# Statistics pass moved to a four-slot ring with its own load semaphores

A Trainium2 kernel in raw Bass, reviewed for correctness before it was run.

## The reference

~~~python
import numpy as np
import jax
import jax.numpy as jnp
def _softmax(x, axis=-1):
    return jax.nn.softmax(x, axis=axis)
def _gelu(x):
    return jax.nn.gelu(x, approximate=True)
def _silu(x):
    return jax.nn.silu(x)
def _sigmoid(x):
    return jax.nn.sigmoid(x)
def _layernorm(x, axis=-1, eps=1e-5):
    m = jnp.mean(x, axis=axis, keepdims=True)
    v = jnp.var(x, axis=axis, keepdims=True)
    return (x - m) / jnp.sqrt(v + eps)
def _scatter_add(tgt, idx, src, axis=0):
    return tgt.at[idx].add(src)
def _segment_sum(src, seg, n):
    return jax.ops.segment_sum(src, seg, n)
kernel_name = 'mk_conv_preact_d1_conv_nchw64_bc1bca'
def setup_inputs(seed: int = 0):
    np.random.seed(seed)
    _w = jnp.asarray
    def _rec_inputs():
        import jax
        import jax.numpy as jnp
        _gk = jax.random.key(seed)
        x = -7.109e-05 + 0.9999 * jax.random.normal(jax.random.fold_in(_gk, 1), (16, 64, 256, 256), jnp.float32)
        return x
    x = _rec_inputs()
    def _L0_conv_setup():
        import jax, jax.numpy as jnp
        import numpy as np
        EPS = 1e-08
        QMAX = 127.0
        def _act_quant(x):
            xc = jnp.clip(x, -8.0, 8.0)
            s = jnp.maximum(jnp.max(jnp.abs(jax.lax.stop_gradient(xc))), EPS) / QMAX
            x_int = jnp.clip(jnp.round(xc / s), -QMAX, QMAX)
            return xc + jax.lax.stop_gradient(x_int * s - xc)
        def _weight_quant(w):
            s = jnp.maximum(jnp.mean(jnp.abs(w), axis=(1, 2, 3), keepdims=True), EPS)
            w_q = jnp.clip(jnp.round(w / s), -1.0, 1.0)
            return w + jax.lax.stop_gradient(w_q * s - w)
        key = jax.random.key(seed)
        k1, k2 = jax.random.split(key)
        x = jax.random.normal(k1, (16, 64, 256, 256), dtype=jnp.float32)
        w = jax.random.normal(k2, (64, 64, 1, 1), dtype=jnp.float32) * np.sqrt(2.0 / 64.0)
        return {'x': x, 'weight': w}
    _L0_conv_all = _L0_conv_setup()
    _L0_conv_in = {k: v for k, v in _L0_conv_all.items() if k in ('weight', )}
    del _L0_conv_all
    return {
        "x": x,
        "L0_conv_weight": _L0_conv_in["weight"],
    }
def reference(x, L0_conv_weight):
    import jax
    import jax.numpy as jnp
    def _L0_conv_ref(x, weight):
        import jax, jax.numpy as jnp
        import numpy as np
        EPS = 1e-08
        QMAX = 127.0
        def _act_quant(x):
            xc = jnp.clip(x, -8.0, 8.0)
            s = jnp.maximum(jnp.max(jnp.abs(jax.lax.stop_gradient(xc))), EPS) / QMAX
            x_int = jnp.clip(jnp.round(xc / s), -QMAX, QMAX)
            return xc + jax.lax.stop_gradient(x_int * s - xc)
        def _weight_quant(w):
            s = jnp.maximum(jnp.mean(jnp.abs(w), axis=(1, 2, 3), keepdims=True), EPS)
            w_q = jnp.clip(jnp.round(w / s), -1.0, 1.0)
            return w + jax.lax.stop_gradient(w_q * s - w)
        xq = _act_quant(x)
        wq = _weight_quant(weight)
        return jax.lax.conv_general_dilated(xq, wq, window_strides=(1, 1), padding=((0, 0), (0, 0)), lhs_dilation=(1, 1), rhs_dilation=(1, 1), dimension_numbers=('NCHW', 'OIHW', 'NCHW'), feature_group_count=1)
    def _gn(v, G=32, eps=1e-5):
        B_, C_, H_, W_ = v.shape
        g = v.reshape(B_, G, C_ // G, H_, W_)
        m = jnp.mean(g, axis=(2, 3, 4), keepdims=True)
        s = jnp.var(g, axis=(2, 3, 4), keepdims=True)
        return ((g - m) / jnp.sqrt(s + eps)).reshape(v.shape)
    def _ln_c(v, eps=1e-6):
        m = jnp.mean(v, axis=1, keepdims=True)
        s = jnp.var(v, axis=1, keepdims=True)
        return (v - m) / jnp.sqrt(s + eps)
    def _ln_t(v, eps=1e-5):
        m = jnp.mean(v, axis=-1, keepdims=True)
        s = jnp.var(v, axis=-1, keepdims=True)
        return (v - m) / jnp.sqrt(s + eps)
    def _to_tokens(v):
        B_, C_, H_, W_ = v.shape
        return v.reshape(B_, C_, H_ * W_).transpose(0, 2, 1)
    def _from_tokens(t, like):
        B_, C_, H_, W_ = like.shape
        return t.transpose(0, 2, 1).reshape(B_, C_, H_, W_)
    x = x + _L0_conv_ref(_gn(x), L0_conv_weight)
    return x
_drawn_inputs = setup_inputs
def setup_inputs(seed=0):
    import zlib
    import numpy as np
    out = dict(_drawn_inputs(seed))
    spreads = {}
    factors = {}
    for name, (base, spread) in spreads.items():
        noise = np.random.default_rng([zlib.crc32(name.encode()), seed]).standard_normal(out[name].shape)
        drawn = base * np.exp(spread * noise) if base else spread * noise
        out[name] = jnp.asarray(drawn.astype(out[name].dtype))
    for name, factor in factors.items():
        out[name] = (out[name] * factor).astype(out[name].dtype)
    return out
~~~

## The kernel before

This version passed the check below.

~~~python
from contextlib import ExitStack
import concourse.bass as bass
from concourse import mybir
ALU = mybir.AluOpType
ACT = mybir.ActivationFunctionType
AX_X = mybir.AxisListType.X
F32 = mybir.dt.float32
BF16 = mybir.dt.bfloat16
P = 128
COLS = 4096
SLOTS = 8
BANK = 512
HALF = COLS // 2
GROUPS_NORM = 32
GN_EPS = 1e-5
QUANT_EPS = 1e-8
QMAX = 127.0
CLIP = 8.0
ROUND = 1.5 * 2**23
RELOAD_LAG = 3
PAIRED = 1088
def preact_quant_conv_kernel(nc: bass.Bass, x: bass.AP, weight: bass.AP, out: bass.AP):
    B, C, H, W = x.shape
    PIX = H * W
    CO = weight.shape[0]
    assert CO == C and 2 * C == P and P % C == 0
    group_size = (C // GROUPS_NORM) * PIX
    GP = group_size // COLS
    GC = P // GP
    CHUNKS = B * C * PIX // (P * COLS)
    TURNS = CHUNKS // SLOTS
    TILES = B * C // P
    TC = PIX // COLS
    CH_G = C // GROUPS_NORM
    KC = P // (CH_G * GC)
    assert GP == 32 and GC == 4 and CHUNKS == TILES * KC == TILES * TC and TC % SLOTS == 0
    x_flat = x.rearrange("b c h w -> (b c h w)")
    x_groups = x_flat.rearrange("(k p f) -> k p f", p=P, f=COLS)
    x_rows = x_flat.rearrange("(t p c f) -> t c p f", t=TILES, p=P, f=COLS)
    out_rows = out.rearrange("b c h w -> (b c h w)").rearrange("(t p c f) -> t c p f", t=TILES, p=P, f=COLS)
    w_rows = weight.rearrange("o i a b -> o (i a b)")
    with ExitStack() as ctx:
        def sb(name, shape, dt=F32):
            return ctx.enter_context(nc.sbuf_tensor(name, shape, dt))
        def sem(name):
            return ctx.enter_context(nc.semaphore(name))
        ring = sb("ring", [P, SLOTS, COLS])
        levels = sb("levels", [P, 2, COLS])
        rounded = sb("rounded", [P, 2, COLS], BF16)
        clipped = sb("clipped", [P, 2, COLS], BF16)
        act_junk = [levels[:, 0, b * HALF:b * HALF + COLS - 2 * PAIRED] for b in range(2)]
        dve_junk = [levels[:, 1, b * HALF:b * HALF + PAIRED] for b in range(2)]
        act_sums = sb("act_sums", [P, SLOTS])
        dve_sums = sb("dve_sums", [P, SLOTS])
        group_stats = sb("group_stats", [P, 2, CHUNKS])
        square_sums = sb("square_sums", [P, CHUNKS])
        square_maxs = sb("square_maxs", [P, CHUNKS])
        var_eps = sb("var_eps", [P, CHUNKS])
        std = sb("std", [P, CHUNKS])
        work = sb("work", [P, 2, CHUNKS])
        largest = sb("largest", [P, 1])
        peak = sb("peak", [1, 2])
        amax = sb("amax", [P, 8])
        act_affine = sb("act_affine", [P, 2, TILES])
        tile_affine = sb("tile_affine", [P, TC // SLOTS, 2, 1])
        out_scale = sb("out_scale", [P, 1])
        w_wide = sb("w_wide", [P, P])
        w_small = sb("w_small", [P, 4])
        w_below = sb("w_below", [P, P])
        w_tern = sb("w_tern", [P, P], BF16)
        w_lhsT = sb("w_lhsT", [P, P], BF16)
        ident = sb("ident", [P, P])
        ident_bf = sb("ident_bf", [P, P], BF16)
        neg_mean_of = sb("neg_mean_of", [P, P])
        ones_row = sb("ones_row", [1, P])
        pick = clipped[:, :, :].rearrange("p b n -> p (b n)").bitcast(F32)[:, 0:KC * (P + GC * CH_G)]
        product = ctx.enter_context(nc.psum_tensor("product", [P, 2, HALF], F32))
        banks = product[:, :, :].rearrange("p h (b n) -> p (h b) n", n=BANK)
        means_ps = [banks[:, s, 0:1] for s in range(SLOTS)]
        w_ps = banks[:, SLOTS - 1, 0:P]
        var_ps = banks[:, 0, 0:CHUNKS]
        picked_ps = banks[:, 1, 0:2 * TILES].rearrange("p (s t) -> p s t", s=2)
        row_ps = banks[0:1, 2, 0:P]
        peak_ps = banks[:, 3, 0:1]
        w_cleared = sem("w_cleared")
        w_loaded = sem("w_loaded")
        zeroed = sem("zeroed")
        consts_ready = sem("consts_ready")
        w_tern_ready = sem("w_tern_ready")
        w_transposed = sem("w_transposed")
        w_lhsT_ready = sem("w_lhsT_ready")
        loaded = [sem(f"loaded{s}") for s in range(SLOTS)]
        act_summed = sem("act_summed")
        dve_summed = sem("dve_summed")
        mean_made = sem("mean_made")
        mean_kept = sem("mean_kept")
        squared = sem("squared")
        maxed = sem("maxed")
        var_made = sem("var_made")
        var_kept = sem("var_kept")
        std_guess = sem("std_guess")
        rstd_kept = sem("rstd_kept")
        picked = sem("picked")
        rows_maxed = sem("rows_maxed")
        row_turned = sem("row_turned")
        peak_kept = sem("peak_kept")
        peak_spread = sem("peak_spread")
        amax_guess = sem("amax_guess")
        quant_ready = sem("quant_ready")
        vec_step = sem("vec_step")
        tile_affine_set = sem("tile_affine_set")
        scaled = sem("scaled")
        round_done = sem("round_done")
        clip_done = sem("clip_done")
        multiplied = sem("multiplied")
        combined = sem("combined")
        stored = [sem(f"stored{s}") for s in range(SLOTS)]
        block = ctx.enter_context(nc.Block())
        @block.sync
        def _(sp):
            for s in range(SLOTS):
                sp.dma_start(ring[:, s, :], x_groups[s]).then_inc(loaded[s], 16)
            with sp.Fori(1, TURNS) as turn:
                for s in range(SLOTS):
                    sp.wait_ge(maxed, turn * SLOTS + (s - SLOTS + 1))
                    sp.dma_start(ring[:, s, :], x_groups[turn * SLOTS + s]).then_inc(loaded[s], 16)
            for s in range(SLOTS):
                sp.wait_ge(maxed, CHUNKS - SLOTS + s + 1)
                sp.dma_start(ring[:, s, :], x_rows[0, s]).then_inc(loaded[s], 16)
            def row_tile(t, first=False, last=False):
                for c in range(TC):
                    s = c % SLOTS
                    sp.wait_ge(combined, t * (2 * TC) + 2 * (c + 1))
                    sp.dma_start(out_rows[t, c], ring[:, s, :]).then_inc(stored[s], 16)
                    n = c - RELOAD_LAG + SLOTS
                    if (first and n < SLOTS) or (last and n >= TC):
                        continue
                    s = n % SLOTS
                    sp.wait_ge(stored[s], t * (16 * TC // SLOTS) + 16 * (n // SLOTS))
                    src = x_rows[t, n] if n < TC else x_rows[t + 1, n - TC]
                    sp.dma_start(ring[:, s, :], src).then_inc(loaded[s], 16)
            row_tile(0, first=True)
            with sp.Fori(1, TILES - 1) as t:
                row_tile(t)
            row_tile(TILES - 1, last=True)
            for s in range(SLOTS):
                sp.wait_ge(stored[s], 16 * CHUNKS // SLOTS)
        @block.gpsimd
        def _(pool):
            pool.memset(w_wide[:, :], 0.0).then_inc(w_cleared, 1)
            pool.memset(ident[:, :], 0.0).then_inc(zeroed, 1)
            pool.memset(ident_bf[:, :], 0.0).then_inc(zeroed, 1)
            pool.memset(pick, 0.0).then_inc(zeroed, 1)
            pool.wait_ge(zeroed, 3)
            for m in (ident, ident_bf):
                pool.affine_select(out=m[:, :], in_=m[:, :], compare_op=ALU.not_equal, fill=1.0, base=0,
                                   pattern=[[-1, P]], channel_multiplier=1).then_inc(consts_ready, 1)
            step = P + CH_G * GC
            spots = pick.rearrange("p (k n) -> p k n", n=step)[:, :, 0:CH_G * GC]
            spots = spots.rearrange("p k (j e) -> p k j e", e=CH_G)
            pool.affine_select(out=spots, in_=spots, compare_op=ALU.not_equal, fill=1.0, base=0,
                               pattern=[[0, KC], [-GP, GC], [0, CH_G]], channel_multiplier=1).then_inc(consts_ready, 1)
        CONSTS = 2 + 1 + 1 + GC
        @block.scalar
        def _(act):
            act.wait_ge(w_cleared, 1)
            for b in range(2):
                rows = slice(b * C, (b + 1) * C)
                act.dma_start(w_wide[rows, rows], w_rows).then_inc(w_loaded, 16)
            def row_sums(s, loads):
                act.wait_ge(loaded[s], loads)
                nc.scalar.activation(act_junk[s % 2], ring[:, s, 2 * PAIRED:COLS], ACT.Copy,
                                     accum_out=act_sums[:, s:s + 1]).then_inc(act_summed, 1)
            def squares(s, k):
                act.wait_ge(mean_kept, k + 1)
                nc.scalar.activation(ring[:, s, :], ring[:, s, :], ACT.Square,
                                     bias=group_stats[:, 0, bass.ds(k, 1)],
                                     accum_out=square_sums[:, bass.ds(k, 1)]).then_inc(squared, 1)
            row_sums(0, 16)
            def turn_of_ring(turn, last=False):
                for s in range(SLOTS):
                    if s + 1 < SLOTS:
                        row_sums(s + 1, turn * 16 + 16)
                    elif not last:
                        row_sums(0, turn * 16 + 32)
                    squares(s, turn * SLOTS + s)
            with act.Fori(0, TURNS - 1) as turn:
                turn_of_ring(turn)
            turn_of_ring(TURNS - 1, last=True)
            act.wait_ge(var_kept, 1)
            nc.scalar.activation(std[:, :], var_eps[:, :], ACT.Sqrt).then_inc(std_guess, 1)
            act.wait_ge(peak_spread, 1)
            nc.scalar.activation(amax[:, 0:1], peak_ps, ACT.Sqrt).then_inc(amax_guess, 1)
            act.wait_ge(quant_ready, 1)
            def row_tile(t, first=False):
                for c in range(TC):
                    h = c // SLOTS
                    if c % SLOTS == 0:
                        nc.scalar.activation(tile_affine[:, h, :, :], act_affine[:, :, bass.ds(t, 1)],
                                             ACT.Copy).then_inc(tile_affine_set, 1)
                        act.wait_ge(tile_affine_set, t * (TC // SLOTS) + (h + 1))
                    s = c % SLOTS
                    act.wait_ge(loaded[s], t * (16 * TC // SLOTS) + 16 * (TURNS + c // SLOTS + 1))
                    if not (first and c < 2):
                        act.wait_ge(round_done, t * TC + (c - 1))
                    nc.scalar.activation(levels[:, c % 2, :], ring[:, s, :], ACT.Identity,
                                         bias=tile_affine[:, h, 1, :],
                                         scale=tile_affine[:, h, 0, :]).then_inc(scaled, 1)
            row_tile(0, first=True)
            with act.Fori(1, TILES) as t:
                row_tile(t)
        @block.vector
        def _(dve):
            steps = [0]
            def then(instruction):
                steps[0] += 1
                instruction.then_inc(vec_step, 1)
                dve.wait_ge(vec_step, steps[0])
            nc.vector.memset(ones_row[:, :], 1.0).then_inc(consts_ready, 1)
            then(nc.vector.memset(neg_mean_of[:, :], 0.0))
            for g in range(GC):
                rows = slice(g * GP, (g + 1) * GP)
                nc.vector.memset(neg_mean_of[rows, rows], -1.0 / group_size).then_inc(consts_ready, 1)
            dve.wait_ge(w_loaded, 32)
            then(nc.vector.tensor_reduce(w_small[:, 0:1], w_wide[:, :], AX_X, ALU.add,
                                         apply_absolute_value=True))
            then(nc.vector.tensor_scalar(w_small[:, 1:2], w_small[:, 0:1], 1.0 / C, QUANT_EPS, ALU.mult, ALU.max))
            then(nc.vector.tensor_scalar(w_small[:, 2:3], w_small[:, 1:2], 0.5, None, ALU.mult))
            then(nc.vector.tensor_scalar(w_small[:, 3:4], w_small[:, 1:2], -0.5, None, ALU.mult))
            then(nc.vector.tensor_scalar(w_below[:, :], w_wide[:, :], w_small[:, 3:4], None, ALU.is_lt))
            nc.vector.scalar_tensor_tensor(w_tern[:, :], w_wide[:, :], w_small[:, 2:3], w_below[:, :],
                                           ALU.is_gt, ALU.subtract).then_inc(w_tern_ready, 1)
            dve.wait_ge(w_transposed, 1)
            nc.vector.tensor_copy(w_lhsT[:, :], w_ps).then_inc(w_lhsT_ready, 1)
            def row_sums(s, loads):
                dve.wait_ge(loaded[s], loads)
                nc.vector.scalar_tensor_tensor(dve_junk[s % 2], ring[:, s, 0:PAIRED], 0.0, ring[:, s, PAIRED:2 * PAIRED],
                                               ALU.add, ALU.add,
                                               accum_out=dve_sums[:, s:s + 1]).then_inc(dve_summed, 1)
            def keep_mean(s, k):
                dve.wait_ge(mean_made, k + 1)
                nc.vector.tensor_copy(group_stats[:, 0, bass.ds(k, 1)], means_ps[s]).then_inc(mean_kept, 1)
            def maxima(s, k):
                dve.wait_ge(squared, k + 1)
                nc.vector.tensor_reduce(square_maxs[:, bass.ds(k, 1)], ring[:, s, :], AX_X, ALU.max).then_inc(maxed, 1)
            row_sums(0, 16)
            row_sums(1, 16)
            keep_mean(0, 0)
            def turn_of_ring(turn, last=False):
                for s in range(SLOTS):
                    k = turn * SLOTS + s
                    if not (last and s + 2 >= SLOTS):
                        row_sums((s + 2) % SLOTS, turn * 16 + 16 * (1 + (s + 2) // SLOTS))
                    if not (last and s + 1 >= SLOTS):
                        keep_mean((s + 1) % SLOTS, k + 1)
                    maxima(s, k)
            with dve.Fori(0, TURNS - 1) as turn:
                turn_of_ring(turn)
            turn_of_ring(TURNS - 1, last=True)
            half_rstd = group_stats[:, 1, :]
            dve.wait_ge(var_made, 1)
            nc.vector.tensor_scalar(var_eps[:, :], var_ps, -1.0, GN_EPS, ALU.mult, ALU.add).then_inc(var_kept, 1)
            dve.wait_ge(std_guess, 1)
            then(nc.vector.reciprocal(work[:, 0, :], std[:, :]))
            then(nc.vector.tensor_tensor(work[:, 1, :], work[:, 0, :], var_eps[:, :], ALU.mult))
            then(nc.vector.tensor_tensor(work[:, 0, :], work[:, 1, :], std[:, :], ALU.add))
            nc.vector.reciprocal(half_rstd, work[:, 0, :]).then_inc(rstd_kept, 1)
            dve.wait_ge(rstd_kept, 1)
            then(nc.vector.tensor_tensor(work[:, 0, :], square_maxs[:, :], half_rstd, ALU.mult))
            then(nc.vector.tensor_tensor(work[:, 1, :], work[:, 0, :], half_rstd, ALU.mult))
            nc.vector.tensor_reduce(largest[:, :], work[:, 1, :], AX_X, ALU.max).then_inc(rows_maxed, 1)
            dve.wait_ge(row_turned, 1)
            then(nc.vector.tensor_reduce(peak[:, 0:1], row_ps, AX_X, ALU.max))
            then(nc.vector.tensor_scalar(peak[:, 0:1], peak[:, 0:1], 4.0, CLIP * CLIP, ALU.mult, ALU.min))
            nc.vector.tensor_scalar(peak[:, 1:2], peak[:, 0:1], QUANT_EPS * QUANT_EPS, None,
                                    ALU.max).then_inc(peak_kept, 1)
            dve.wait_ge(amax_guess, 1)
            then(nc.vector.reciprocal(amax[:, 1:2], amax[:, 0:1]))
            then(nc.vector.tensor_tensor(amax[:, 2:3], amax[:, 1:2], peak_ps, ALU.mult))
            then(nc.vector.tensor_tensor(amax[:, 3:4], amax[:, 2:3], amax[:, 0:1], ALU.add))
            then(nc.vector.reciprocal(amax[:, 4:5], amax[:, 3:4]))
            then(nc.vector.tensor_scalar(amax[:, 5:6], amax[:, 4:5], 4.0 * QMAX, None, ALU.mult))
            dve.wait_ge(picked, 1)
            then(nc.vector.tensor_scalar(act_affine[:, 0, :], picked_ps[:, 1, :], amax[:, 5:6], None, ALU.mult))
            then(nc.vector.tensor_tensor(act_affine[:, 1, :], act_affine[:, 0, :], picked_ps[:, 0, :], ALU.mult))
            nc.vector.tensor_scalar(out_scale[:, :], amax[:, 3:4], 0.5 / QMAX, w_small[:, 1:2],
                                    ALU.mult, ALU.mult).then_inc(quant_ready, 1)
            dve.wait_ge(quant_ready, 1)
            def quantise(b, k, first=False):
                dve.wait_ge(scaled, k + 1)
                nc.vector.tensor_scalar(rounded[:, b, :], levels[:, b, :], ROUND, -ROUND,
                                        ALU.add, ALU.add).then_inc(round_done, 1)
                dve.wait_ge(round_done, k + 1)
                if not first:
                    dve.wait_ge(multiplied, k * 2 - 2)
                nc.vector.tensor_scalar(clipped[:, b, :], rounded[:, b, :], QMAX, -QMAX,
                                        ALU.min, ALU.max).then_inc(clip_done, 1)
            def combine(s, k):
                for h in range(2):
                    cols = slice(h * HALF, (h + 1) * HALF)
                    dve.wait_ge(multiplied, k * 2 + h + 1)
                    nc.vector.scalar_tensor_tensor(ring[:, s, cols], product[:, h, :], out_scale[:, :],
                                                   ring[:, s, cols], ALU.mult, ALU.add).then_inc(combined, 1)
            quantise(0, 0, first=True)
            def row_tile(t, first=False, last=False):
                for c in range(TC):
                    k = t * TC + c
                    if not (last and c + 1 == TC):
                        quantise((c + 1) % 2, k + 1, first=first and c < 1)
                    combine(c % SLOTS, k)
            row_tile(0, first=True)
            with dve.Fori(1, TILES - 1) as t:
                row_tile(t)
            row_tile(TILES - 1, last=True)
        @block.tensor
        def _(pe):
            pe.wait_ge(consts_ready, CONSTS)
            pe.wait_ge(w_tern_ready, 1)
            pe.matmul(w_ps, w_tern[:, :], ident_bf[:, :], start=True, stop=True).then_inc(w_transposed, 1)
            def mean(s, k):
                out_col = means_ps[s]
                pe.wait_ge(act_summed, k + 1)
                pe.matmul(out_col, neg_mean_of[:, :], act_sums[:, s:s + 1], start=True, stop=False)
                pe.wait_ge(dve_summed, k + 1)
                pe.matmul(out_col, neg_mean_of[:, :], dve_sums[:, s:s + 1],
                          start=False, stop=True).then_inc(mean_made, 1)
            with pe.Fori(0, TURNS) as turn:
                for s in range(SLOTS):
                    mean(s, turn * SLOTS + s)
            pe.wait_ge(squared, CHUNKS)
            pe.matmul(var_ps, neg_mean_of[:, :], square_sums[:, :], start=True, stop=True).then_inc(var_made, 1)
            pe.wait_ge(rstd_kept, 1)
            stats = group_stats[:, :, :].rearrange("p s (t k) -> p s t k", k=KC)
            for k in range(KC):
                mm = pe.matmul(picked_ps, pick[:, k * P:(k + 1) * P], stats[:, :, :, k],
                               start=(k == 0), stop=(k == KC - 1))
            mm.then_inc(picked, 1)
            pe.wait_ge(rows_maxed, 1)
            pe.matmul(row_ps, largest[:, :], ident[:, :], start=True, stop=True).then_inc(row_turned, 1)
            pe.wait_ge(peak_kept, 1)
            pe.matmul(peak_ps, ones_row[:, :], peak[:, 1:2], start=True, stop=True).then_inc(peak_spread, 1)
            pe.wait_ge(w_lhsT_ready, 1)
            pe.wait_ge(quant_ready, 1)
            def row_tile(t, first=False):
                for c in range(TC):
                    k = t * TC + c
                    pe.wait_ge(clip_done, k + 1)
                    for h in range(2):
                        if not (first and c == 0):
                            pe.wait_ge(combined, k * 2 + (h - 1))
                        for n in range(HALF // BANK):
                            col = h * HALF + n * BANK
                            mm = pe.matmul(product[:, h, n * BANK:(n + 1) * BANK], w_lhsT[:, :],
                                           clipped[:, c % 2, col:col + BANK], start=True, stop=True)
                        mm.then_inc(multiplied, 1)
            row_tile(0, first=True)
            with pe.Fori(1, TILES) as t:
                row_tile(t)
_INS = ['x', 'L0_conv_weight']
_OUTS = [((16, 64, 256, 256), 'float32')]
def kernel(**inputs):
    import numpy as _np
    import concourse.bacc as _bacc
    from concourse import mybir as _mybir
    from concourse.bass_utils import run_bass_kernel_spmd as _run
    nc = _bacc.Bacc("TRN2", target_bir_lowering=False, num_devices=1)
    arrays, args = {}, []
    for name in _INS:
        a = _np.ascontiguousarray(inputs[name])
        arrays[f"in_{name}_dram"] = a
        args.append(nc.dram_tensor(f"in_{name}_dram", a.shape, _mybir.dt.from_np(a.dtype), kind="ExternalInput").ap())
    for i, (shape, dtype) in enumerate(_OUTS):
        dt = _mybir.dt.from_np(_np.dtype(dtype))
        args.append(nc.dram_tensor(f"out_{i}_dram", shape, dt, kind="ExternalOutput").ap())
    preact_quant_conv_kernel(nc, *args)
    r = _run(nc, [arrays], core_ids=[0])
    return r.results[0]["out_0_dram"]
~~~

## The change

The first pass, which gathers group means, square sums and maxima, now cycles through only `R1 = 4` of the eight ring slots. Its loads signal a new semaphore family, `grouped`. The second pass keeps all eight slots and is the only user of `loaded`, so its wait values count from zero instead of from the first pass's total. Trip counts, slot indices and lookahead arithmetic on the DMA, scalar, vector and tensor queues are rewritten in terms of `R1`.

~~~diff
--- before.py
+++ after.py
@@ -27,9 +27,10 @@
     group_size = (C // GROUPS_NORM) * PIX
     GP = group_size // COLS
     GC = P // GP
     CHUNKS = B * C * PIX // (P * COLS)
-    TURNS = CHUNKS // SLOTS
+    R1 = 4
+    TURNS = CHUNKS // R1
     TILES = B * C // P
     TC = PIX // COLS
     CH_G = C // GROUPS_NORM
     KC = P // (CH_G * GC)
@@ -89,8 +90,9 @@
         w_tern_ready = sem("w_tern_ready")
         w_transposed = sem("w_transposed")
         w_lhsT_ready = sem("w_lhsT_ready")
         loaded = [sem(f"loaded{s}") for s in range(SLOTS)]
+        grouped = [sem(f"grouped{s}") for s in range(R1)]
         act_summed = sem("act_summed")
         dve_summed = sem("dve_summed")
         mean_made = sem("mean_made")
         mean_kept = sem("mean_kept")
@@ -117,16 +119,16 @@
         stored = [sem(f"stored{s}") for s in range(SLOTS)]
         block = ctx.enter_context(nc.Block())
         @block.sync
         def _(sp):
+            for s in range(R1):
+                sp.dma_start(ring[:, s, :], x_groups[s]).then_inc(grouped[s], 16)
+            with sp.Fori(1, TURNS) as turn:
+                for s in range(R1):
+                    sp.wait_ge(maxed, turn * R1 + (s - R1 + 1))
+                    sp.dma_start(ring[:, s, :], x_groups[turn * R1 + s]).then_inc(grouped[s], 16)
             for s in range(SLOTS):
-                sp.dma_start(ring[:, s, :], x_groups[s]).then_inc(loaded[s], 16)
-            with sp.Fori(1, TURNS) as turn:
-                for s in range(SLOTS):
-                    sp.wait_ge(maxed, turn * SLOTS + (s - SLOTS + 1))
-                    sp.dma_start(ring[:, s, :], x_groups[turn * SLOTS + s]).then_inc(loaded[s], 16)
-            for s in range(SLOTS):
-                sp.wait_ge(maxed, CHUNKS - SLOTS + s + 1)
+                sp.wait_ge(maxed, CHUNKS - R1 + min(s, R1-1) + 1)
                 sp.dma_start(ring[:, s, :], x_rows[0, s]).then_inc(loaded[s], 16)
             def row_tile(t, first=False, last=False):
                 for c in range(TC):
                     s = c % SLOTS
@@ -167,9 +169,9 @@
             for b in range(2):
                 rows = slice(b * C, (b + 1) * C)
                 act.dma_start(w_wide[rows, rows], w_rows).then_inc(w_loaded, 16)
             def row_sums(s, loads):
-                act.wait_ge(loaded[s], loads)
+                act.wait_ge(grouped[s], loads)
                 nc.scalar.activation(act_junk[s % 2], ring[:, s, 2 * PAIRED:COLS], ACT.Copy,
                                      accum_out=act_sums[:, s:s + 1]).then_inc(act_summed, 1)
             def squares(s, k):
                 act.wait_ge(mean_kept, k + 1)
@@ -177,14 +179,14 @@
                                      bias=group_stats[:, 0, bass.ds(k, 1)],
                                      accum_out=square_sums[:, bass.ds(k, 1)]).then_inc(squared, 1)
             row_sums(0, 16)
             def turn_of_ring(turn, last=False):
-                for s in range(SLOTS):
-                    if s + 1 < SLOTS:
+                for s in range(R1):
+                    if s + 1 < R1:
                         row_sums(s + 1, turn * 16 + 16)
                     elif not last:
                         row_sums(0, turn * 16 + 32)
-                    squares(s, turn * SLOTS + s)
+                    squares(s, turn * R1 + s)
             with act.Fori(0, TURNS - 1) as turn:
                 turn_of_ring(turn)
             turn_of_ring(TURNS - 1, last=True)
             act.wait_ge(var_kept, 1)
@@ -199,9 +201,9 @@
                         nc.scalar.activation(tile_affine[:, h, :, :], act_affine[:, :, bass.ds(t, 1)],
                                              ACT.Copy).then_inc(tile_affine_set, 1)
                         act.wait_ge(tile_affine_set, t * (TC // SLOTS) + (h + 1))
                     s = c % SLOTS
-                    act.wait_ge(loaded[s], t * (16 * TC // SLOTS) + 16 * (TURNS + c // SLOTS + 1))
+                    act.wait_ge(loaded[s], t * (16 * TC // SLOTS) + 16 * (c // SLOTS + 1))
                     if not (first and c < 2):
                         act.wait_ge(round_done, t * TC + (c - 1))
                     nc.scalar.activation(levels[:, c % 2, :], ring[:, s, :], ACT.Identity,
                                          bias=tile_affine[:, h, 1, :],
@@ -232,9 +234,9 @@
                                            ALU.is_gt, ALU.subtract).then_inc(w_tern_ready, 1)
             dve.wait_ge(w_transposed, 1)
             nc.vector.tensor_copy(w_lhsT[:, :], w_ps).then_inc(w_lhsT_ready, 1)
             def row_sums(s, loads):
-                dve.wait_ge(loaded[s], loads)
+                dve.wait_ge(grouped[s], loads)
                 nc.vector.scalar_tensor_tensor(dve_junk[s % 2], ring[:, s, 0:PAIRED], 0.0, ring[:, s, PAIRED:2 * PAIRED],
                                                ALU.add, ALU.add,
                                                accum_out=dve_sums[:, s:s + 1]).then_inc(dve_summed, 1)
             def keep_mean(s, k):
@@ -246,14 +248,14 @@
             row_sums(0, 16)
             row_sums(1, 16)
             keep_mean(0, 0)
             def turn_of_ring(turn, last=False):
-                for s in range(SLOTS):
-                    k = turn * SLOTS + s
-                    if not (last and s + 2 >= SLOTS):
-                        row_sums((s + 2) % SLOTS, turn * 16 + 16 * (1 + (s + 2) // SLOTS))
-                    if not (last and s + 1 >= SLOTS):
-                        keep_mean((s + 1) % SLOTS, k + 1)
+                for s in range(R1):
+                    k = turn * R1 + s
+                    if not (last and s + 2 >= R1):
+                        row_sums((s + 2) % R1, turn * 16 + 16 * (1 + (s + 2) // R1))
+                    if not (last and s + 1 >= R1):
+                        keep_mean((s + 1) % R1, k + 1)
                     maxima(s, k)
             with dve.Fori(0, TURNS - 1) as turn:
                 turn_of_ring(turn)
             turn_of_ring(TURNS - 1, last=True)
@@ -324,10 +326,10 @@
                 pe.wait_ge(dve_summed, k + 1)
                 pe.matmul(out_col, neg_mean_of[:, :], dve_sums[:, s:s + 1],
                           start=False, stop=True).then_inc(mean_made, 1)
             with pe.Fori(0, TURNS) as turn:
-                for s in range(SLOTS):
-                    mean(s, turn * SLOTS + s)
+                for s in range(R1):
+                    mean(s, turn * R1 + s)
             pe.wait_ge(squared, CHUNKS)
             pe.matmul(var_ps, neg_mean_of[:, :], square_sums[:, :], start=True, stop=True).then_inc(var_made, 1)
             pe.wait_ge(rstd_kept, 1)
             stats = group_stats[:, :, :].rearrange("p s (t k) -> p s t k", k=KC)
~~~

## The check

The check is the build for the chip, then a run in the instruction-level simulator with its race detector on. The run must end, and the outputs must be finite and agree with the reference within bounds. The ways it can end:

A. it passes
B. a data race: two accesses to the same memory (SBUF, PSUM or DRAM) that nothing orders, a PSUM bank conflict among them
C. a semaphore race: a wait that different increments can meet, or an increment or clear that is not ordered with a wait and can change what the wait sees
D. deadlock or hang: instructions wait on each other for ever, whether the build finds the cycle, the simulator stops, or the run times out
E. NaN or inf turns up in an output or on the way
F. wrong values: finite, but they differ from the reference by more than the check allows
G. a read of memory that was never written or still holds another tile's data, or an access out of bounds
H. the build refuses the kernel: no space, an operand or instruction that the hardware rules do not allow, or a check of the builder such as low-precision accumulation
I. the chip stops the program with an error

## The review, before the run

**Numbers.** CHUNKS = 128, R1 = 4, TURNS = 32, TILES = 8, TC = 16, KC = 16. 128 divides by 4, so no chunk is dropped. Every use of `TURNS` was checked: the SP, ACT, DVE and PE loops, and the former `loaded` offset, which is gone.

**Ring slot reuse (SP against ACT and DVE).** Chunk k overwrites the slot of chunk k-4. SP waits `maxed >= turn * R1 + (s - R1 + 1)`, which is k-3, the count after `maxima(k-4)`. That maximum follows `squared`, which follows `mean_kept`, `mean_made`, and both `act_summed` and `dve_summed`. All four users of the old contents are therefore finished.

**`grouped` counts.** Each slot gets 32 loads, ending at 512.
- ACT waits `turn*16+16`, or `turn*16+32` for the wrap to slot 0.
- DVE waits `turn * 16 + 16 * (1 + (s + 2) // R1)`, so s = 2, 3 ask for the next turn's load.
- In the last turn (31) both ask for 512, and the `last` guards skip chunks 128 and 129.
- The next load of a slot is issued only after `maxed`, hence after both engines' waits. No partial count from a later DMA can satisfy a wait.

**Deadlock with four slots.** At step k, DVE's `row_sums` for chunk k+2 needs a load gated on `maxima(k-2)`, which is already issued. ACT's `row_sums(k+1)` needs `maxima(k-3)`. `keep_mean(k+1)` needs ACT's sums of k+1, which sit behind `squares(k-1)` and thus `keep_mean(k-1)`. No cycle exists.

**Mean banks, the place deserving least trust.** `means_ps[s]` now recurs after 4 chunks instead of 8, and the `start=True` matmul waits only for `act_summed >= k+1`. ACT issues `row_sums` of chunk k after `squares` of k-2, which waited for `mean_kept >= k-1`. `keep_mean(k-4)` only brings `mean_kept` to k-3, so the old read is ordered with two chunks to spare. PE and DVE meanwhile work on different banks.

**`act_sums` and `dve_sums` columns.** ACT rewrites a column for chunk k+4 after `mean_kept >= k+3`, so PE has read it. DVE rewrites a column for chunk k+2, last used by k-2, after `keep_mean(k)`. Columns 4–7 are never read.

**Junk buffers.** `s % 2` still alternates across the wrap, since 4 is even. The rewrite two chunks later follows `mean_kept` on ACT and `mean_made` on DVE.

**Other PSUM regions.** `w_ps` in bank 7 no longer shares with any mean and is rewritten only after `w_lhsT_ready`. `var_ps` in bank 0 waits `squared >= CHUNKS`, which implies every mean was copied out. `picked_ps`, `row_ps` and `peak_ps` come later in the same chain.

**Handover between passes.** SP waits for 125, 126, 127 and 128 on slots 0–3, exactly the maxima of chunks 124–127. Slots 4–7 wait for 128, stricter than needed because nothing used them earlier.

**Second-pass counts.** `t * 32 + 16 * (c // SLOTS + 1)` gives 16 for the first load, 32 for c = 8 and 48 for t = 1. Each slot is loaded twice per tile, so this is exact. `stored`, `combined`, `round_done` and `multiplied` do not depend on the change. The final `stored` wait of 256 matches 16 stores per slot.

**Uninitialised reads.** Slots 4–7 are first written by the `x_rows` loads and read only after `loaded[s]`.

**Build limits.** Four semaphores are added to 47 explicit ones, under the 256 on the core, of which some are reserved. Buffers, dtypes and operand shapes are unchanged.

**Numerics.** The same sums are made in the same column split, and `group_stats`, `square_sums` and `square_maxs` are still indexed by k = `turn * R1 + s`, covering 0–127 once.

Chances: A 95%, B 1.5%, C 1%, D 1%, E 0.2%, F 0.6%, G 0.3%, H 0.3%, I 0.1%.

Forecast: A

## The result

The version passed the check.

## Which parts matter

Each of these was run through the same check:

- the change without its part at lines 171 to 182 (from `act.wait_ge(loaded[s], loads)`) of the kernel before: was refused by the build ("IndexError: For AP AP { tensor: Py(0x7f261b0200e0), offset: Int(0), ap: BoxedI64Pairs([[256, 128], [128, 2], [1, 128]]), const_val: None, runtime_checks: RuntimeChecks(None), dep_tracking_offset: None }, index DynSlice(start=128, size=1, step=1), with start_max=128, for dimension 2 is out of range [0, 128). This range may be overly conservative - you can refine it with nc.s_assert_within/ge/le() /   line 166, in preact_quant_conv_kernel: @block.scalar /   line 191, in _: turn_of_ring(TURNS - 1, last=True)")
- the change without its part at lines 203 to 236 (from `act.wait_ge(loaded[s], t * (16 * TC // SLOTS) + 16 * (TURNS + c // SLO`) of the kernel before: deadlocked ("DeadlockException: Deadlock detected! / simulate(): machine quiescent with 12 timeline(s) still parked — deadlock: /   core 0 I-1472: parked on DeviceAcquire { device: Engine { engine: PE, component: WAIT_STAGE }, role: OTHER, parts: DeviceParts { mask: 65535, mode: 0 } }")

## Why

Leaving out the ACT loop head (lines 171 to 182) stopped the build. Leaving out the two waits in lines 203 to 236 deadlocked. Where no run is named, the rest is read from the code.

**Trip counts and indices.** `TURNS = CHUNKS // R1` is 32. Each loop must pair `range(R1)` with `turn * R1 + s`, so k covers 0 to 127 once. The first omitted-part run kept `squares(s, turn * R1 + s)` but put `range(SLOTS)` back. Inside `act.Fori(0, TURNS - 1)` the largest index is 30·4+7 = 127, which still fits. In `turn_of_ring(TURNS - 1, last=True)`, s = 4 gives 31·4+4 = 128. The build named that value: `start=128`, out of range `[0, 128)`. That run also restored ACT's wait on `loaded[s]`, and the refusal came before it could matter.

**Which semaphore the loads raise.** In the second omitted-part run DVE's `row_sums` waits on `loaded[s]` again, while the first-pass loads raise `grouped[s]`.
- On DVE, `row_sums(0, 16)` stands before `turn_of_ring`, so before any `maxima`.
- On SP, the first increment of `loaded[0]` stands after the `Fori`. The first wait of that loop asks `maxed` for 4 + (0 - 4 + 1) = 1.

DVE therefore waits for a load that SP issues later, and SP waits for a maximum that DVE issues later. The message as printed shows an instruction parked on PE's wait stage but names no semaphore, so this cycle is derived from the code.

The same part restores ACT's second-pass value, 16·(32+0+1) = 528 at t = 0. `loaded[0]` ends at 256, so that wait could never be met. DVE blocks earlier, so the run does not test it. That slip alone was not run.

**Slot reuse.** The load of chunk k waits for `maxed >= k - 3`, the count after `maxima(k - 4)`. That maximum waits on `squared`, which waits on the mean and so on both partial sums. All use of the old contents has ended.

**Lookahead against ring size.** At step k, DVE runs `row_sums` for k+2 before `maxima(k)`. With four slots the load of k+2 needs only `maxima(k - 2)`. With `R1 = 2` it would need `maxima(k)`, later on the same queue, and would hang (not run). An odd R1 would also break the alternation of `dve_junk[s % 2]` at the wrap (not run).

**Load counts.** `grouped[s]` rises once per turn, and the next load of a slot waits on `maxed`, after both engines passed their waits. The Trainium skill's page "DMA: Bandwidth & Descriptors" says an intermediate count does not tell which bytes have landed, and asks for one semaphore per in-flight slot. The ring loads follow that.

**Mean banks.** `means_ps[s]` recurs after four chunks. `mean(k)` waits for `act_summed >= k + 1`. ACT's sums of k follow `squares` of k-2, which waited for `mean_kept >= k - 1`. The old column was read once `mean_kept` reached k-3.

**Handover.** `CHUNKS - R1 + min(s, R1-1) + 1` gives 125, 126, 127, 128, then 128 for slots 4 to 7. Using `s` without the `min` would ask slot 4 for 129, which `maxed` never reaches (not run).

The runs do not isolate the PE loop, the mean banks, the handover or the DVE loop. The pass shows only that they hold together.

## On a chip

The pass does not show whether four slots keep enough loads in flight, so the speed on a chip stays open; no timing was shown. The ordering of the ring loads against their users rests on semaphore waits in the code, which do not depend on how long a load takes.

## The review in hindsight

The review was right. What decided it was putting numbers to the users of the old ring size. It wrote that "Every use of `TURNS` was checked", worked `grouped` out to 512, and found the second-pass values 16, 32 and 48. It also noted that k covers 0–127 once. The two omitted-part runs restore the ACT loop range and old `loaded` waits, and both fail; neither reached the second-pass wait.

The deadlock paragraph also did the needed work. It compared each engine's lookahead with the load it depends on, finding `maxima(k-2)` for DVE and `maxima(k-3)` for ACT. The distance of four for the mean banks was closed with `mean_kept` counts of k-1 against k-3.

One small gap: it did not say how small the ring could become before the DVE lookahead of two deadlocks. That margin is why this lookahead does not hang with four slots.

## What to carry to other kernels

When a ring changes size, list each loop that walks it and check that the slot range and the chunk index use the same constant; evaluate the last trip, where the first omitted-part run went out of range by one. When loads move to a new semaphore, every wait for those loads must move with them. The second omitted-part run, with old waits left behind, deadlocked. Keep one DMA semaphore per in-flight slot, as the Trainium skill's page "DMA: Bandwidth & Descriptors" asks.
